# A change to a kernel

A Trainium2 kernel in Tile. Each change is traced through the code before it is run; then its result is given, and at the end why.

## The kernel

This version passes the check below. Lines that stand in the diff are not repeated here, as marked.

~~~python
from contextlib import ExitStack
import concourse.bass as bass
import concourse.tile as tile
from concourse import mybir
from concourse.masks import make_identity
from concourse._compat import with_exitstack
F32 = mybir.dt.float32
BF16 = mybir.dt.bfloat16
AF = mybir.ActivationFunctionType
ALU = mybir.AluOpType
AX = mybir.AxisListType
P = 128
T = 512
NST = 16
NTAP = 4
RANK = 8
GROUP = 16
HEAD = 64
@with_exitstack
def kernel_body(
    ctx: ExitStack,
    tc: tile.TileContext,
    x: bass.AP,
    norm_g: bass.AP,
    norm_b: bass.AP,
    in_w: bass.AP,
    conv_w: bass.AP,
    conv_b: bass.AP,
    xp_w: bass.AP,
    dt_w: bass.AP,
    dt_b: bass.AP,
    a_log: bass.AP,
    d_par: bass.AP,
    op_w: bass.AP,
    proj_w: bass.AP,
    proj_b: bass.AP,
    skip: bass.AP,
    wqk: bass.AP,
    wv: bass.AP,
    b_qkv: bass.AP,
    w_out: bass.AP,
    b_out: bass.AP,
    out: bass.AP,
):
    nc = tc.nc
    B, C, L = x.shape
    NC = C // P
    NT = L // T
    DI = conv_b.shape[0]
    NH = DI // P
    SUB = T // P
    LANE = 32
    NP = 3 * LANE
    BLK = 32
    KS = P // BLK
    NQ = NST // KS
    NJ = P // BLK
# ... lines 58 to 72 stand in the diff
        return xt
    def load_x(b, t, why):
        return load(cols(x, b)[:, :, t * T : (t + 1) * T], f"x{why}_{b}_{t}")
    ident = const.tile([P, P], F32, tag="ident", name="ident")
    make_identity(nc, ident)
    ones_c = const.tile([P, P], F32, tag="ones_c", name="ones_c")
    nc.vector.memset(ones_c, 1.0 / C)
    grp = const.tile([P, P // GROUP, GROUP], F32, tag="grp", name="grp")
    nc.gpsimd.memset(grp, 1.0 / GROUP)
    nc.gpsimd.affine_select(
        out=grp, in_=grp, compare_op=ALU.is_ge, fill=0.0, base=0,
        pattern=[[-GROUP, P // GROUP], [0, GROUP]], channel_multiplier=1,
    )
    nc.gpsimd.affine_select(
        out=grp, in_=grp, compare_op=ALU.is_ge, fill=0.0, base=GROUP - 1,
        pattern=[[GROUP, P // GROUP], [0, GROUP]], channel_multiplier=-1,
    )
    grp = grp.rearrange("p g i -> p (g i)")
    sel = const.tile([NP, NQ, KS, BLK], BF16, tag="sel", name="sel")
    for i in range(3):
        r = slice(i * LANE, (i + 1) * LANE)
        nc.vector.tensor_copy(
            sel[r].rearrange("p q k i -> p (q k) i"),
            ident[r, i * LANE : i * LANE + NST].unsqueeze(2).to_broadcast([LANE, NST, BLK]),
        )
    sel = sel.rearrange("p q k i -> p q (k i)")
    fold = const.tile([P, BLK], F32, tag="fold", name="fold")
    for k in range(KS):
        r = slice(k * BLK, (k + 1) * BLK)
        nc.vector.tensor_copy(fold[r, :], ident[r, r])
    eps = const.tile([P, 1], F32, tag="eps", name="eps")
    nc.vector.memset(eps, 1e-5)
    mhalf = const.tile([P, NC], F32, tag="mhalf", name="mhalf")
    nc.vector.memset(mhalf, -0.5)
    def column(v, n, name):
        t = const.tile([P, n], F32, tag=name, name=name)
        nc.scalar.dma_start(t, v.rearrange("(c p) -> p c", p=P))
        return t
    def rows(v, t, queue=nc.scalar):
        queue.dma_start(t, v.rearrange("(c p) f -> p c f", p=P))
        return t
    def const_rows(v, name):
        return rows(v, const.tile([P, v.shape[0] // P, v.shape[1]], F32, tag=name, name=name))
    w_cv = const.tile([P, NTAP, DI], F32, tag="w_cv", name="w_cv")
    w_x = wk.tile([P, DI], F32, tag="bx", name="w_x", bufs=3)
    nc.scalar.dma_start(w_x, in_w[:, 0:DI])
    conv_bc = wk.tile([P, NTAP, DI], F32, tag="h", name="conv_bc", bufs=2)
    nc.scalar.dma_start(conv_bc, conv_w.partition_broadcast(P))
    nc.vector.tensor_tensor(w_cv, conv_bc, w_x.unsqueeze(1).to_broadcast([P, NTAP, DI]), ALU.mult)
    w_z = const.tile([P, DI], F32, tag="w_z", name="w_z")
    nc.scalar.dma_start(w_z, in_w[:, DI : 2 * DI])
    cb = column(conv_b, NH, "cb")
    w_xp = const.tile([P, NH, NP + RANK + NST], F32, tag="w_xp", name="w_xp")
    nc.vector.memset(w_xp, 0.0)
    for i in range(3):
        nc.scalar.dma_start(
            w_xp[:, :, i * LANE : i * LANE + NST],
            xp_w[:, RANK + NST : RANK + 2 * NST].rearrange("(c p) f -> p c f", p=P),
        )
    nc.scalar.dma_start(
        w_xp[:, :, NP:], xp_w[:, 0 : RANK + NST].rearrange("(c p) f -> p c f", p=P)
    )
    w_dt = const.tile([RANK, DI], F32, tag="w_dt", name="w_dt")
    nc.scalar.dma_start(w_dt, dt_w)
    dtb = column(dt_b, NH, "dtb")
    dpar = column(d_par, NH, "dpar")
    g_sb = column(norm_g, NC, "g_sb")
    b_sb = column(norm_b, NC, "b_sb")
    a_sb = const_rows(a_log, "a_sb")
    w_op = const_rows(op_w, "w_op")
    sk = const.tile([P, 1], F32, tag="sk", name="sk")
    nc.scalar.dma_start(sk, skip.partition_broadcast(P))
    w_pr = const_rows(proj_w, "w_pr")
    pb = column(proj_b, NC, "pb")
    w_qk = const_rows(wqk, "w_qk")
    bqk = const.tile([NP, 2 * C], BF16, tag="bqk", name="bqk")
    b_all = wk.tile([NP, 2 * C], F32, tag="bx", name="b_all", bufs=3)
    nc.scalar.dma_start(b_all, b_qkv[0 : 2 * C].partition_broadcast(NP))
    bv = column(b_qkv[2 * C : 3 * C], NC, "bv")
    bo = column(b_out, NC, "bo")
    def parts3(parts, rest, src, mid, low):
        r1, r2 = slice(LANE, 2 * LANE), slice(2 * LANE, 3 * LANE)
        nc.vector.tensor_tensor(rest, src, parts, ALU.subtract)
        low.tensor_copy(parts[r1, :], rest[r1, :])
        low.tensor_copy(mid[r2, :], rest[r2, :])
        low.tensor_tensor(parts[r2, :], rest[r2, :], mid[r2, :], ALU.subtract)
    b_mid = wk.tile([NP, 2 * C], BF16, tag="mid", name="b_mid", bufs=1)
    nc.vector.tensor_copy(bqk, b_all)
    parts3(bqk, b_all, b_all, b_mid, nc.vector)
    a_k = const.tile([P, NH, KS, NQ], F32, tag="a_k", name="a_k")
    nc.scalar.activation(a_k, a_sb.rearrange("p e (q k) -> p e k q", k=KS), AF.Exp)
    nc.vector.tensor_scalar(a_k, a_k, -1.0, None, ALU.mult)
    a_t = const.tile([P, NH, NJ, NQ], F32, tag="a_t", name="a_t")
    for k in range(KS):
        for j in range(NJ):
            nc.sync.dma_start(
                a_t[k * BLK : (k + 1) * BLK, :, j, :], a_k[j * BLK : (j + 1) * BLK, :, k, :]
            )
# ... lines 171 to 177 stand in the diff
        nc.vector.tensor_tensor(pb[:, o : o + 1], pb[:, o : o + 1], pw[:, 0:1], ALU.add)
    for c in range(NC):
        nc.vector.tensor_scalar(w_pr[:, c, :], w_pr[:, c, :], g_sb[:, c : c + 1], None, ALU.mult)
    def stats_tile(name):
        return small.tile([P, NC, NT, 6], F32, tag="stats", name=name)
    def stats_end(stats, name):
        mv = small.tile([P, NC, 2], F32, tag="mv", name=f"mv_{name}")
        for c in range(NC):
            nc.vector.bn_aggr(mv[:, c, :], stats[:, c, :, :].rearrange("p t s -> p (t s)"))
# ... lines 187 to 193 stand in the diff
        nc.vector.tensor_tensor(dev, cm, gm, ALU.subtract)
# ... lines 195 to 201 stand in the diff
        off = small.tile([P, NC], F32, tag="off", name=f"off_{name}", bufs=4)
        ngm = small.tile([P, NC], F32, tag="ngm", name=f"ngm_{name}", bufs=4)
        nc.vector.tensor_scalar(ngm, gm, -1.0, None, ALU.mult)
        nc.vector.tensor_tensor(off, ngm, gr, ALU.mult)
        return gr, off, ngm
    def group_norm(dst, xt, norm):
        gr, off, _ = norm
        for c in range(NC):
            nc.scalar.activation(
# ... lines 211 to 465 stand in the diff
                        if c % 2:
                            yield
                    nc.scalar.activation(qk[:, j * C : (j + 1) * C], pq, AF.Relu)
# ... lines 469 to 487 stand in the diff
            r = slice(i * HEAD, (i + 1) * HEAD)
            nc.vector.tensor_reduce(nrm[r, :], kq[r, :, r], AX.X, ALU.add)
        nc.vector.tensor_scalar(nrm, nrm, 1e-6, None, ALU.add)
        nc.vector.reciprocal(nrm, nrm)
        for i in range(P // HEAD):
            r = slice(i * HEAD, (i + 1) * HEAD)
            nc.vector.tensor_tensor(
                kqn[r, :, r], kq[r, :, r],
                nrm[r, :].unsqueeze(2).to_broadcast([HEAD, NC, HEAD]), ALU.mult,
            )
        yield
# ... lines 499 to 513 stand in the diff
                if p % 2:
                    yield
            nc.scalar.activation(m3[:, m, :], pm, AF.Copy, scale=gr[:, m : m + 1])
        ob = small.tile([P, NC], F32, tag="ob", name=f"ob_{b}")
# ... lines 518 to 529 stand in the diff
            nc.vector.tensor_tensor(ob[:, o : o + 1], pm[:, 0:1], bo[:, o : o + 1], ALU.add)
            yield
        for o in range(NC):
            r = slice(o * P, (o + 1) * P)
            nc.vector.tensor_tensor(m3[:, o, r], m3[:, o, r], ident, ALU.add)
        for t in range(NT):
            x1 = load(x1s[t], f"xb_{b}_{t}")
            yield
# ... lines 538 to 555 stand in the diff
            pass
    def input_norm(b):
        stats = stats_tile(f"st0_{b}")
        yield from stats0(stats, b)
# ... lines 560 to 629 stand in the diff
    import concourse.tile as _tile
    from concourse import mybir as _mybir
    from concourse.bass_utils import run_bass_kernel_spmd as _run
    a = {k: _np.asarray(v) for k, v in inputs.items()}
    x = a["x"]
    n_b, n_c, hh, ww = x.shape
    l0 = {k[8:]: v for k, v in a.items() if k.startswith("L0_conv_")}
    l1 = {k[8:]: v for k, v in a.items() if k.startswith("L1_conv_")}
    heads = n_c // HEAD
    laid = {
        "x": x.reshape(n_b, n_c, hh * ww),
        "norm_g": l0["norm_g"],
        "norm_b": l0["norm_b"],
        "in_w": l0["in_proj_w"].T,
        "conv_w": l0["conv_w"].T,
        "conv_b": l0["conv_b"],
        "xp_w": l0["x_proj_w"].T,
        "dt_w": l0["dt_proj_w"].T,
        "dt_b": l0["dt_proj_b"],
        "a_log": l0["A_log"],
        "d_par": l0["D_param"],
        "op_w": l0["out_proj_w"].T,
        "proj_w": l0["proj_w"].T,
        "proj_b": l0["proj_b"],
        "skip": l0["skip_scale"],
        "wqk": l1["w_qkv"][: 2 * n_c].T,
        "wv": l1["w_qkv"][2 * n_c :],
        "b_qkv": l1["b_qkv"],
        "w_out": l1["w_out"].reshape(n_c, HEAD, heads).transpose(2, 1, 0).reshape(n_c, n_c),
        "b_out": l1["b_out"],
    }
    nc = _bacc.Bacc("TRN2", target_bir_lowering=False, num_devices=1)
    arrays, args = {}, []
    for name, v in laid.items():
        v = _np.ascontiguousarray(v)
        arrays[f"in_{name}_dram"] = v
        args.append(
            nc.dram_tensor(f"in_{name}_dram", v.shape, _mybir.dt.from_np(v.dtype), kind="ExternalInput").ap()
        )
    args.append(
        nc.dram_tensor("out_0_dram", (n_b, n_c, hh * ww), _mybir.dt.from_np(_np.dtype("float32")), kind="ExternalOutput").ap()
    )
    with _tile.TileContext(nc) as tc:
        kernel_body(tc, *args)
    r = _run(nc, [arrays], core_ids=[0])
    return r.results[0]["out_0_dram"].reshape(n_b, n_c, hh, ww)
~~~

## The check

Each version is built for the chip and then run in the instruction-level simulator with its race detector on. The run must end, and the outputs must be finite and agree with the reference within bounds. A version can fail by a data race, a semaphore race, a deadlock, NaN or inf, wrong values, a read of memory that it has not written, or a refusal by the build. The simulator fills memory that was never written with NaN and refuses most reads of bytes that still belong to an earlier tile. Tile gives a tile its slot at its first write; tiles of one tag take their slots in the order in which the code first writes them, while other ready work may be reordered; a deadlock over slots is found when the kernel is built. The race detector takes semaphore waits and drains, with what follows from them, as order. Queue order serves between TensorE's matmuls and transposes, except in the row-tile case below; on another engine it does not order a compute instruction's write after an earlier compute instruction's read, whatever the distance. It also counts as data races, when nothing orders them, two engines on one PSUM bank and 32-partition quadrant, reads included; two matmuls from different row tiles of one tiling mode into one bank and quadrant; and two Pool instructions in which different Q7 cores both read or both write the same 16 partitions, the cores being counted from each operand's start partition. A wait on an engine's compute instruction covers its earlier compute instructions. Most reads of SBUF or PSUM bytes last written under another tensor's name are refused, padding included.

## Change 1, to the kernel above

~~~diff
--- before.py
+++ after.py
@@ -58,15 +58,20 @@
     const = ctx.enter_context(tc.tile_pool(name="const", bufs=1))
     small = ctx.enter_context(tc.tile_pool(name="small", bufs=2))
     wk = ctx.enter_context(tc.tile_pool(name="wk", bufs=2))
+    LEAD = 2
     dram = ctx.enter_context(tc.tile_pool(name="dram", bufs=2, space=bass.MemoryType.DRAM))
-    ps_y = ctx.enter_context(tc.tile_pool(name="ps_y", bufs=NH, space=bass.MemoryType.PSUM))
+    ps_y = ctx.enter_context(tc.tile_pool(name="ps_y", bufs=1, space=bass.MemoryType.PSUM))
     ps_c = ctx.enter_context(tc.tile_pool(name="ps_c", bufs=1, space=bass.MemoryType.PSUM))
-    ps_d = ctx.enter_context(tc.tile_pool(name="ps_d", bufs=NH, space=bass.MemoryType.PSUM))
-    ps_w = ctx.enter_context(tc.tile_pool(name="ps_w", bufs=3, space=bass.MemoryType.PSUM))
+    ps_d = ctx.enter_context(tc.tile_pool(name="ps_d", bufs=LEAD, space=bass.MemoryType.PSUM))
+    ps_w = ctx.enter_context(tc.tile_pool(name="ps_w", bufs=4, space=bass.MemoryType.PSUM))
     def work_bank(name):
         return ps_w.tile([P, T], F32, tag="w", name=name)
     def cols(v, b):
         return v[b].rearrange("(c p) l -> p c l", p=P)
+    def mm(out_, lhsT, rhs, **how):
+        work["mm"] += (0.25 if rhs.dtype == BF16 else 1.0) * rhs.shape[-1] / T
+        nc.tensor.matmul(out_, lhsT, rhs, **how)
+    work = {"mm": 0.0}
     def load(src, name):
         xt = wk.tile([P, NC, T], F32, tag="x", name=name, bufs=3)
         nc.sync.dma_start(xt, src)
@@ -171,7 +176,7 @@
     for o in range(NC):
         pw = work_bank(f"pw_{o}")
         for c in range(NC):
-            nc.tensor.matmul(
+            mm(
                 pw[:, 0:1], w_pr[:, c, o * P : (o + 1) * P], b_sb[:, c : c + 1],
                 start=(c == 0), stop=(c == NC - 1),
             )
@@ -187,7 +192,7 @@
         cm = small.tile([P, NC], F32, tag="cm", name=f"cm_{name}")
         nc.vector.tensor_copy(cm, mv[:, :, 0])
         pm = work_bank(f"pm_{name}")
-        nc.tensor.matmul(pm[:, 0:NC], grp, cm, start=True, stop=True)
+        mm(pm[:, 0:NC], grp, cm, start=True, stop=True)
         gm = small.tile([P, NC], F32, tag="gm", name=f"gm_{name}")
         nc.vector.tensor_copy(gm, pm[:, 0:NC])
         dev = small.tile([P, NC], F32, tag="dev", name=f"dev_{name}")
@@ -195,7 +200,7 @@
         nc.vector.tensor_tensor(dev, dev, dev, ALU.mult)
         nc.vector.tensor_tensor(dev, dev, mv[:, :, 1], ALU.add)
         pv = work_bank(f"pv_{name}")
-        nc.tensor.matmul(pv[:, 0:NC], grp, dev, start=True, stop=True)
+        mm(pv[:, 0:NC], grp, dev, start=True, stop=True)
         gr = small.tile([P, NC], F32, tag="gr", name=f"gr_{name}", bufs=4)
         nc.vector.tensor_scalar(gr, pv[:, 0:NC], 1e-5, None, ALU.add)
         nc.gpsimd.tensor_tensor(gr, gr, mhalf, ALU.pow)
@@ -211,255 +216,245 @@
                 dst[:, c, :], xt[:, c, :], AF.Identity,
                 bias=off[:, c : c + 1], scale=gr[:, c : c + 1],
             )
+            if c % 2:
+                yield
     def bc(v, n):
         return v.unsqueeze(1).to_broadcast([P, n, v.shape[-1]])
     def layer_norm(v, name, gained):
         mu = work_bank(f"mu_{name}")
         for c in range(NC):
-            nc.tensor.matmul(mu, ones_c, v[:, c, :], start=(c == 0), stop=(c == NC - 1))
+            mm(mu, ones_c, v[:, c, :], start=(c == 0), stop=(c == NC - 1))
             if c % 2:
                 yield
         nc.vector.tensor_tensor(v, v, bc(mu, NC), ALU.subtract)
         yield
         var = work_bank(f"var_{name}")
-        for c in range(NC):
-            sq = wk.tile([P, T], F32, tag="sq", name=f"sq_{name}_{c}")
-            nc.scalar.activation(sq, v[:, c, :], AF.Square)
-            nc.tensor.matmul(var, ones_c, sq, start=(c == 0), stop=(c == NC - 1))
+        sqs = []
+        for c in range(NC + 2):
+            if c < NC:
+                sqs.append(wk.tile([P, T], F32, tag="sq", name=f"sq_{name}_{c}", bufs=4))
+                nc.scalar.activation(sqs[c], v[:, c, :], AF.Square)
+            if c >= 2:
+                mm(var, ones_c, sqs[c - 2], start=(c == 2), stop=(c == NC + 1))
             if c % 2:
                 yield
-        rs = wk.tile([P, T], F32, tag="sq", name=f"rs_{name}")
+        rs = wk.tile([P, T], F32, tag="sq", name=f"rs_{name}", bufs=4)
         nc.scalar.activation(rs, var, AF.Ln, bias=eps)
         nc.scalar.activation(var, rs, AF.Exp, scale=-0.5)
         yield
+        nc.vector.tensor_tensor(v, v, bc(var, NC), ALU.mult)
+        yield
         if gained:
             for c in range(NC):
-                nc.vector.scalar_tensor_tensor(
-                    v[:, c, :], v[:, c, :], g_sb[:, c : c + 1], var, ALU.mult, ALU.mult
+                nc.scalar.activation(
+                    v[:, c, :], v[:, c, :], AF.Identity,
+                    bias=b_sb[:, c : c + 1], scale=g_sb[:, c : c + 1],
                 )
-                nc.scalar.activation(v[:, c, :], v[:, c, :], AF.Identity, bias=b_sb[:, c : c + 1])
-        else:
-            nc.vector.tensor_tensor(v, v, bc(var, NC), ALU.mult)
-        yield
-    def normed(xn, prev, b, t, norm):
+                if c % 2:
+                    yield
+    def normed(xn, pad, prev_pad, b, t, norm):
         body = xn[:, :, NTAP - 1 : NTAP - 1 + T]
         nc.sync.dma_start(body, cols(x, b)[:, :, t * T : (t + 1) * T])
         yield
-        if prev is None:
+        if prev_pad is None:
             nc.gpsimd.memset(xn[:, :, 0 : NTAP - 1], 0.0)
         else:
-            nc.gpsimd.tensor_copy(xn[:, :, 0 : NTAP - 1], prev[:, :, T : T + NTAP - 1])
-        group_norm(body, body, norm)
-        yield
+            nc.gpsimd.tensor_copy(xn[:, :, 0 : NTAP - 1], prev_pad)
+        yield from group_norm(body, body, norm)
         yield from layer_norm(body, f"a_{b}_{t}", True)
+        nc.gpsimd.tensor_copy(pad, xn[:, :, T : T + NTAP - 1])
     def projected(ym, stats, x1, b, t):
         nm = f"{b}_{t}"
+        yield from layer_norm(ym, f"b_{nm}", False)
         xt = load_x(b, t, "r")
-        yield from layer_norm(ym, f"b_{nm}", False)
         for o in range(NC):
             pp = work_bank(f"pp_{nm}_{o}")
             for c in range(NC):
-                nc.tensor.matmul(
+                mm(
                     pp, w_pr[:, c, o * P : (o + 1) * P], ym[:, c, :],
                     start=(c == 0), stop=(c == NC - 1),
                 )
-                if c == 1:
+                if c % 2:
                     yield
             nc.vector.scalar_tensor_tensor(
                 xt[:, o, :], pp, pb[:, o : o + 1], xt[:, o, :], ALU.add, ALU.add
             )
             nc.vector.bn_stats(stats[:, o, t, :], xt[:, o, :])
-            yield
         nc.sync.dma_start(x1, xt)
-    stretch = {"from": 0, "after": None}
-    def close_stretch(behind):
-        order = mybir.DependencyInfo(mybir.DependencyClass.NoSync, mybir.DependencyReason.DATA)
-        traced = list(nc.cur_bb.bb.instructions)
-        for i in traced[stretch["from"] :]:
-            if i.engine != mybir.EngineType.Activation or i is behind:
-                continue
-            if stretch["after"] is not None and i is not stretch["after"]:
-                tc.add_manual_dep(i, stretch["after"].name, order, reason="stretch")
-            if behind is not None:
-                tc.add_manual_dep(behind, i.name, order, reason="stretch")
-        stretch["from"] = len(traced)
-    def silu(v):
-        ins = nc.scalar.activation(v, v, AF.Silu).ins
-        close_stretch(ins)
-        back = nc.scalar.preload_act_table_set("natural_log_exp_and_others")
-        back = getattr(back, "ins", back)
-        tc.add_manual_dep(
-            back, ins.name,
-            mybir.DependencyInfo(mybir.DependencyClass.NoSync, mybir.DependencyReason.DATA),
-            reason="stretch",
-        )
-        stretch["after"] = back
-    def front_tiles(nm):
-        return {
-            n: wk.tile([rows_, *shape], dt_, tag=n, name=f"{n}_{nm}")
-            for n, rows_, shape, dt_ in (
-                ("xz", P, (2, NH, T), F32),
-                ("parts", NP, (T,), BF16),
-            )
-        }
-    def front(f, xn, c, nm):
-        xz, parts = f["xz"], f["parts"]
-        both = wk.tile([P, 2, NH, T], F32, tag="dt", name=f"dt_{nm}", bufs=1)
-        dt, dtx = both[:, 0], both[:, 1]
-        xc, sz = f["xc"], f["sz"] = xz[:, 0], xz[:, 1]
+    def inputs(f, xn, c, nm):
+        xz = f["xz"] = wk.tile([P, 2, NH, T], F32, tag="xz", name=f"xz_{nm}", bufs=3)
+        pc = [None] * NH
         for e in range(NH):
-            pc = work_bank(f"pc_{nm}_{e}")
+            pc[e] = work_bank(f"pc_{nm}_{e}")
             for k in range(NTAP):
-                nc.tensor.matmul(
-                    pc, w_cv[:, k, e * P : (e + 1) * P], xn[:, c, k : k + T],
+                mm(
+                    pc[e], w_cv[:, k, e * P : (e + 1) * P], xn[:, c, k : k + T],
                     start=(k == 0), stop=(k == NTAP - 1),
                 )
-                if k == 1:
-                    yield
-            nc.scalar.activation(xc[:, e, :], pc, AF.Identity, bias=cb[:, e : e + 1])
-            pz = work_bank(f"pz_{nm}_{e}")
-            nc.tensor.matmul(
-                pz, w_z[:, e * P : (e + 1) * P], xn[:, c, NTAP - 1 : NTAP - 1 + T],
+            yield
+            nc.scalar.activation(xz[:, 0, e, :], pc[e], AF.Identity, bias=cb[:, e : e + 1])
+        pz = [None] * NH
+        for e in range(NH):
+            pz[e] = work_bank(f"pz_{nm}_{e}")
+            mm(
+                pz[e], w_z[:, e * P : (e + 1) * P], xn[:, c, NTAP - 1 : NTAP - 1 + T],
                 start=True, stop=True,
             )
-            nc.scalar.copy(sz[:, e, :], pz)
-            yield
-        silu(xz)
-        yield
-        pd = work_bank(f"pd_{nm}")
+            yield
+            nc.scalar.copy(xz[:, 1, e, :], pz[e])
+    def time_banks(f, nm):
+        f["pt"] = [work_bank(f"pt_{nm}_{e}") for e in range(NH)]
         for e in range(NH):
-            nc.tensor.matmul(
-                pd[0 : NP + RANK + NST, :], w_xp[:, e, :], xc[:, e, :],
-                start=(e == 0), stop=(e == NH - 1),
-            )
-        dtr = wk.tile([RANK + NST, T], F32, tag="dtr", name=f"dtr_{nm}", bufs=1)
-        nc.scalar.copy(dtr, pd[NP : NP + RANK + NST, :])
-        b_rows = dram.tile([NST, T], F32, tag="b_rows", name=f"b_rows_{nm}")
-        nc.sync.dma_start(b_rows, dtr[RANK:, :])
-        f["b_rows"] = b_rows
-        nc.scalar.copy(parts, pd[0:NP, :])
-        w = wk.tile([P, NH, T], F32, tag="w", name=f"w_{nm}", bufs=1)
-        mid = wk.tile([NP, T], BF16, tag="mid", name=f"mid_{nm}", bufs=1)
-        parts3(parts, w[0:NP, 0, :], pd[0:NP, :], mid, nc.gpsimd)
-        yield
+            mm(f["pt"][e], w_dt[:, e * P : (e + 1) * P], f["dtr"][0:RANK, :], start=True, stop=True)
+    def time_steps(f, nm):
+        both = f["both"] = wk.tile([P, 2, NH, T], F32, tag="dt", name=f"dt_{nm}", bufs=1)
         for e in range(NH):
-            pt = work_bank(f"pt_{nm}_{e}")
-            nc.tensor.matmul(
-                pt, w_dt[:, e * P : (e + 1) * P], dtr[0:RANK, :], start=True, stop=True
-            )
-            nc.scalar.activation(dt[:, e, :], pt, AF.Softplus, bias=dtb[:, e : e + 1])
-        nc.gpsimd.tensor_tensor(dtx, dt, xc, ALU.mult)
-        f["d_rows"] = []
-        for v in range(2):
-            d_rows = dram.tile([P, NH, T], F32, tag=f"d_rows{v}", name=f"d_rows{v}_{nm}")
-            nc.sync.dma_start(d_rows, both[:, v])
-            f["d_rows"].append(d_rows)
-        yield
-        spread(f, 0, nm)
-        yield
+            nc.scalar.activation(
+                both[:, 0, e, :], f["pt"][e], AF.Softplus, bias=dtb[:, e : e + 1]
+            )
+    def to_rows(f, v, nm):
+        if v:
+            nc.gpsimd.tensor_tensor(f["both"][:, 1], f["both"][:, 0], f["xz"][:, 0], ALU.mult)
+        d_rows = dram.tile([P, NH, T], F32, tag=f"d_rows{v}", name=f"d_rows{v}_{nm}")
+        nc.sync.dma_start(d_rows, f["both"][:, v])
+        f["d_rows", v] = d_rows
     def spread(f, e, nm):
         d = wk.tile([P, 2, NJ, T], F32, tag="d_all", name=f"d_all_{nm}_{e}")
         for v in range(2):
-            src = f["d_rows"][v].rearrange("(j i) e t -> i e j t", i=BLK)[:, e]
+            src = f["d_rows", v].rearrange("(j i) e t -> i e j t", i=BLK)[:, e]
             for k in range(KS):
                 nc.sync.dma_start(d[k * BLK : (k + 1) * BLK, v], src)
         f["d_all", e] = d
-    def recurrence(f, st, c, first, nm, before, behind):
-        JJ = NJ // 2
-        def b_row(e, q):
-            got = wk.tile([P, T], F32, tag="b_all", name=f"b_all_{nm}_{e}_{q}", bufs=4)
-            for k in range(KS):
-                nc.sync.dma_start(
-                    got[k * BLK : (k + 1) * BLK, :],
-                    f["b_rows"][q * KS + k, :].partition_broadcast(BLK),
-                )
-            return got
-        def c_row(e, q):
-            c_all = ps_c.tile([P, T], F32, tag="c", name=f"c_all_{nm}_{e}_{q}")
-            nc.tensor.matmul(c_all, sel[:, q, :], f["parts"], start=True, stop=True)
-            return c_all
-        groups = [(e, q) for e in range(NH) for q in range(NQ)]
-        b_all = {g: b_row(*g) for g in groups[:NQ]}
-        c_all = c_row(*groups[0])
-        ys = []
-        for n, (e, q) in enumerate(groups):
-            if n == 1:
-                spread(f, 1, nm)
-            if n == NQ - 1:
-                b_all.update({g: b_row(*g) for g in groups[NQ:]})
-            d = f["d_all", e]
-            chs = []
-            for jj in range(JJ):
-                k2 = f"{nm}_{e}_{q}_{jj}"
-                js = slice(jj * 2, jj * 2 + 2)
-                bx = wk.tile([P, 2, T], F32, tag="bx", name=f"bx_{k2}", bufs=3)
-                nc.gpsimd.tensor_tensor(bx, d[:, 1, js, :], bc(b_all[e, q], 2), ALU.mult)
-                h = wk.tile([P, 2, T], F32, tag="h", name=f"h_{k2}", bufs=2)
-                for i in range(2):
-                    j = jj * 2 + i
-                    dA = ps_d.tile([P, T], F32, tag="dA", name=f"dA_{k2}_{i}")
-                    nc.scalar.activation(dA, d[:, 0, j, :], AF.Exp, scale=a_t[:, e, j, q : q + 1])
-                    nc.vector.tensor_tensor_scan(
-                        h[:, i, :], dA, bx[:, i, :],
-                        0.0 if first else st[:, c, e, q, j : j + 1], ALU.mult, ALU.add,
-                    )
-                nc.gpsimd.tensor_copy(st[:, c, e, q, js], h[:, :, T - 1])
-                nc.vector.tensor_tensor(bx, h, bc(c_all, 2), ALU.mult)
-                chs.append(bx)
-                if n == 0 and jj == 0:
-                    before()
-                if jj < JJ - 1:
-                    behind()
-            if n + 1 < len(groups):
-                c_all = c_row(*groups[n + 1])
-            if q == 0:
-                ys.append(ps_y.tile([P, T], F32, tag="y", name=f"y_{nm}_{e}"))
-            for jj in range(JJ):
-                for i in range(2):
-                    r = slice((jj * 2 + i) * BLK, (jj * 2 + i + 1) * BLK)
-                    nc.tensor.matmul(
-                        ys[e][r, :], fold, chs[jj][:, i, :], start=(q == 0), stop=(q == NQ - 1)
-                    )
-            behind()
-        return ys
-    def gated(ys, f, xn, ym, c, nm):
-        xc, sz = f["xc"], f["sz"]
+    def mixers(f, nm):
+        pd = work_bank(f"pd_{nm}")
         for e in range(NH):
-            nc.vector.scalar_tensor_tensor(
-                xc[:, e, :], xc[:, e, :], dpar[:, e : e + 1], ys[e], ALU.mult, ALU.add
-            )
-        nc.gpsimd.tensor_tensor(sz, sz, xc, ALU.mult)
-        po = work_bank(f"po_{nm}")
+            mm(
+                pd[0 : NP + RANK + NST, :], w_xp[:, e, :], f["xz"][:, 0, e, :],
+                start=(e == 0), stop=(e == NH - 1),
+            )
+        yield
+        dtr = f["dtr"] = wk.tile([RANK + NST, T], F32, tag="dtr", name=f"dtr_{nm}", bufs=1)
+        nc.scalar.copy(dtr, pd[NP : NP + RANK + NST, :])
+        b_rows = f["b_rows"] = dram.tile([NST, T], F32, tag="b_rows", name=f"b_rows_{nm}", bufs=3)
+        nc.sync.dma_start(b_rows, dtr[RANK:, :])
+        parts = f["parts"] = wk.tile([NP, T], BF16, tag="parts", name=f"parts_{nm}", bufs=3)
+        nc.scalar.copy(parts, pd[0:NP, :])
+        yield
+        rest_ = wk.tile([P, T], F32, tag="sq", name=f"w_{nm}", bufs=4)[0:NP, :]
+        r1, r2 = slice(LANE, 2 * LANE), slice(2 * LANE, 3 * LANE)
+        nc.vector.tensor_tensor(rest_, pd[0:NP, :], parts, ALU.subtract)
+        yield
+        mid = wk.tile([NP, T], BF16, tag="mid", name=f"mid_{nm}", bufs=1)
+        nc.gpsimd.tensor_copy(parts[r1, :], rest_[r1, :])
+        nc.gpsimd.tensor_copy(mid[r2, :], rest_[r2, :])
+        yield
+        nc.gpsimd.tensor_tensor(parts[r2, :], rest_[r2, :], mid[r2, :], ALU.subtract)
+    JJ = NJ // 2
+    SLOTS = NH * NQ * JJ
+    def place(g):
+        n, r = divmod(g, SLOTS)
+        e, r = divmod(r, NQ * JJ)
+        return n, e, *divmod(r, JJ)
+    b_all, c_all, dAs, bxs, hs, ys = {}, {}, {}, {}, {}, {}
+    def b_row(g):
+        n, e, q, _ = place(g)
+        got = wk.tile([P, T], F32, tag="b_all", name=f"b_all_{g}", bufs=3)
+        for k in range(KS):
+            nc.sync.dma_start(
+                got[k * BLK : (k + 1) * BLK, :],
+                fs[n]["b_rows"][q * KS + k, :].partition_broadcast(BLK),
+            )
+        b_all[g // JJ] = got
+    def c_row(g):
+        n, e, q, _ = place(g)
+        got = ps_c.tile([P, T], F32, tag="c", name=f"c_all_{g}")
+        mm(got, sel[:, q, :], fs[n]["parts"], start=True, stop=True)
+        c_all[g // JJ] = got
+    def decay(k):
+        n, e, q, jj = place(k // 2)
+        j = jj * 2 + k % 2
+        dAs[k] = ps_d.tile([P, T], F32, tag="dA", name=f"dA_{k}")
+        nc.scalar.activation(
+            dAs[k], fs[n]["d_all", e][:, 0, j, :], AF.Exp, scale=a_t[:, e, j, q : q + 1]
+        )
+    def drive(g):
+        n, e, q, jj = place(g)
+        bxs[g] = wk.tile([P, 2, T], F32, tag="bx", name=f"bx_{g}", bufs=3)
+        nc.gpsimd.tensor_tensor(
+            bxs[g], fs[n]["d_all", e][:, 1, jj * 2 : jj * 2 + 2, :], bc(b_all[g // JJ], 2), ALU.mult
+        )
+    def slot(g, last, in_scan, after):
+        n, e, q, jj = place(g)
+        b, t, c = steps[n]
+        js = slice(jj * 2, jj * 2 + 2)
+        if g:
+            keep(g - 1)
+        if g % JJ and g + 5 < last:
+            b_row(g + 5)
+        if g + 1 < last:
+            drive(g + 1)
+        h = hs[g] = wk.tile([P, 2, T], F32, tag="h", name=f"h_{g}", bufs=2)
+        for i in range(2):
+            j = jj * 2 + i
+            nc.vector.tensor_tensor_scan(
+                h[:, i, :], dAs.pop(2 * g + i), bxs[g][:, i, :],
+                0.0 if t == 0 else st[b][:, c, e, q, j : j + 1], ALU.mult, ALU.add,
+            )
+            if 2 * g + i + LEAD < 2 * last:
+                decay(2 * g + i + LEAD)
+        in_scan()
+        nc.vector.tensor_tensor(bxs[g], h, bc(c_all[g // JJ], 2), ALU.mult)
+        if g % JJ and g + 1 < last:
+            c_row(g + 1)
+        if q == 0 and jj == 0:
+            ys[n, e] = ps_y.tile([P, T], F32, tag="y", name=f"y_{n}_{e}")
+        for i in range(2):
+            r = slice((jj * 2 + i) * BLK, (jj * 2 + i + 1) * BLK)
+            mm(ys[n, e][r, :], fold, bxs[g][:, i, :], start=(q == 0), stop=(q == NQ - 1))
+        work["mm"] -= 1
+        del bxs[g]
+        after()
+    def keep(g):
+        n, e, q, jj = place(g)
+        b, _, c = steps[n]
+        nc.gpsimd.tensor_copy(st[b][:, c, e, q, jj * 2 : jj * 2 + 2], hs.pop(g)[:, :, T - 1])
+    def with_d(f, n, e):
+        xc = f["xz"][:, 0, e, :]
+        nc.vector.scalar_tensor_tensor(xc, xc, dpar[:, e : e + 1], ys.pop((n, e)), ALU.mult, ALU.add)
+    def gate(f, e):
+        nc.gpsimd.tensor_tensor(f["xz"][:, 1, e, :], f["xz"][:, 1, e, :], f["xz"][:, 0, e, :], ALU.mult)
+    def out_proj(f, nm):
+        f["po"] = work_bank(f"po_{nm}")
         for e in range(NH):
-            nc.tensor.matmul(po, w_op[:, e, :], sz[:, e, :], start=(e == 0), stop=(e == NH - 1))
-        nc.vector.scalar_tensor_tensor(
-            ym[:, c, :], xn[:, c, NTAP - 1 : NTAP - 1 + T], sk, po, ALU.mult, ALU.add
-        )
+            mm(f["po"], w_op[:, e, :], f["xz"][:, 1, e, :], start=(e == 0), stop=(e == NH - 1))
+    def with_skip(f, xn, c):
+        v = xn[:, c, NTAP - 1 : NTAP - 1 + T]
+        nc.vector.scalar_tensor_tensor(v, v, sk, f["po"], ALU.mult, ALU.add)
     def stats0(stats, b):
         for t in range(NT):
             xt = load_x(b, t, "s")
             yield
             for c in range(NC):
                 nc.vector.bn_stats(stats[:, c, t, :], xt[:, c, :])
-            yield
+                if c % 2:
+                    yield
     def attention(b, x1s, norm):
         kq = wk.tile([P, NC, P], F32, tag="kq", name=f"kq_{b}", bufs=1)
         for t in range(NT):
             gn = load(x1s[t], f"xa_{b}_{t}")
             yield
-            group_norm(gn, gn, norm)
-            yield
+            yield from group_norm(gn, gn, norm)
             for u in range(SUB):
                 nm = f"{b}_{t}_{u}"
                 qk = wk.tile([P, 2 * C], F32, tag="qk", name=f"qk_{nm}", bufs=1)
                 for j in range(2):
                     pq = work_bank(f"pq_{nm}_{j}")
-                    nc.tensor.matmul(
+                    mm(
                         pq, sel[:, 0, 0:1].to_broadcast([NP, P]), bqk[:, j * C : (j + 1) * C],
                         start=True, stop=False,
                     )
                     for c in range(NC):
-                        nc.tensor.matmul(
+                        mm(
                             pq, gn[:, c, u * P : (u + 1) * P], w_qk[:, c, j * C : (j + 1) * C],
                             start=False, stop=(c == NC - 1),
                         )
@@ -469,19 +464,19 @@
                 yield
                 pk = work_bank(f"pk_{nm}").rearrange("p (c d) -> p c d", c=NC)
                 for p in range(NC):
-                    nc.tensor.matmul(
+                    mm(
                         pk[:, p, :], qk[:, p * P : (p + 1) * P],
                         qk[:, C + p * P : C + (p + 1) * P],
                         start=(p == 0), stop=(p == NC - 1), skip_group_check=True,
                     )
+                yield
                 if t == 0 and u == 0:
                     nc.vector.tensor_copy(kq, pk)
                 else:
                     nc.vector.tensor_tensor(kq, pk, kq, ALU.add)
-                yield
         w_o = rows(w_out, wk.tile([P, NC, C], F32, tag="x", name=f"w_o_{b}", bufs=3), nc.sync)
         w_v = rows(wv, wk.tile([P, NC, C], F32, tag="x", name=f"w_v_{b}", bufs=3), nc.sync)
-        kqn = wk.tile([P, NC, P], F32, tag="kqn", name=f"kqn_{b}", bufs=1)
+        kqn = wk.tile([P, NC, P], F32, tag="sq", name=f"kqn_{b}", bufs=4)
         nc.gpsimd.memset(kqn, 0.0)
         nrm = small.tile([P, NC], F32, tag="nrm", name=f"nrm_{b}")
         for i in range(P // HEAD):
@@ -499,15 +494,16 @@
         m2 = wk.tile([P, NC, C], F32, tag="x", name=f"m2_{b}", bufs=3)
         for p in range(NC):
             pm = work_bank(f"pm2_{b}_{p}")
-            nc.tensor.matmul(pm, kqn[:, p, :], w_o[:, p, :], start=True, stop=True)
+            mm(pm, kqn[:, p, :], w_o[:, p, :], start=True, stop=True)
+            yield
             nc.scalar.copy(m2[:, p, :], pm)
-            yield
+        yield
         gr, _, ngm = norm
         m3 = wk.tile([P, NC, C], F32, tag="m3", name=f"m3_{b}", bufs=1)
         for m in range(NC):
             pm = work_bank(f"pm3_{b}_{m}")
             for p in range(NC):
-                nc.tensor.matmul(
+                mm(
                     pm, w_v[:, p, m * P : (m + 1) * P], m2[:, p, :],
                     start=(p == 0), stop=(p == NC - 1),
                 )
@@ -518,12 +514,12 @@
         for o in range(NC):
             pm = work_bank(f"pob_{b}_{o}")
             for p in range(NC):
-                nc.tensor.matmul(
+                mm(
                     pm[:, 0:1], m2[:, p, o * P : (o + 1) * P], bv[:, p : p + 1],
                     start=(p == 0), stop=False,
                 )
             for m in range(NC):
-                nc.tensor.matmul(
+                mm(
                     pm[:, 0:1], m3[:, m, o * P : (o + 1) * P], ngm[:, m : m + 1],
                     start=False, stop=(m == NC - 1),
                 )
@@ -538,18 +534,20 @@
             for o in range(NC):
                 pp = work_bank(f"pr_{b}_{t}_{o}")
                 for m in range(NC):
-                    nc.tensor.matmul(
+                    mm(
                         pp, m3[:, m, o * P : (o + 1) * P], x1[:, m, :],
                         start=(m == 0), stop=(m == NC - 1),
                     )
-                    if m == 1:
+                    if m % 2:
                         yield
-                res = wk.tile([P, T], F32, tag="res", name=f"res_{b}_{t}_{o}")
+                res = wk.tile([P, T], F32, tag="sq", name=f"res_{b}_{t}_{o}", bufs=4)
                 nc.scalar.activation(res, pp, AF.Identity, bias=ob[:, o : o + 1])
                 nc.sync.dma_start(cols(out, b)[:, o, t * T : (t + 1) * T], res)
-                yield
     steps = [(b, t, c) for b in range(B) for t in range(NT) for c in range(NC)]
-    xn, ym, fs, ends = {}, {}, {}, {}
+    N = len(steps)
+    names = [f"{b}_{t}_{c}" for b, t, c in steps]
+    fs = [{} for _ in steps]
+    xn, pads = {}, {}
     norms, stats1, x1s, st = {}, {}, {}, {}
     def run(pieces):
         for _ in pieces:
@@ -560,70 +558,133 @@
         norms[b] = stats_end(stats, f"a{b}")
         yield
     def tile_norm(b, t):
-        xn[b, t] = wk.tile([P, NC, NTAP - 1 + T], F32, tag="xn", name=f"xn_{b}_{t}")
-        yield from normed(xn[b, t], xn[b, t - 1] if t else None, b, t, norms[b])
-    def ready(n):
-        b, t, c = steps[n]
-        fs[n] = front_tiles(f"{b}_{t}_{c}")
-        yield from front(fs[n], xn[b, t], c, f"{b}_{t}_{c}")
-    def end(n):
-        if n < 0:
-            return
-        b, t, c = steps[n]
-        if c == 0:
-            ym[b, t] = wk.tile([P, NC, T], F32, tag="ym", name=f"ym_{b}_{t}", bufs=1)
-        gated(ends.pop(n), fs.pop(n), xn[b, t], ym[b, t], c, f"{b}_{t}_{c}")
+        xn[b, t] = wk.tile([P, NC, NTAP - 1 + T], F32, tag="xn", name=f"xn_{b}_{t}", bufs=3)
+        pads[b, t] = small.tile([P, NC, NTAP - 1], F32, tag="pad", name=f"pad_{b}_{t}")
+        yield from normed(
+            xn[b, t], pads[b, t], pads[b, t - 1] if t else None, b, t, norms[b]
+        )
     def leave(b, t):
         if t == 0:
             stats1[b] = stats_tile(f"st1_{b}")
             x1s[b] = [
-                dram.tile([P, NC, T], F32, tag="x1", name=f"x1_{b}_{i}", bufs=2 * NT)
+                dram.tile([P, NC, T], F32, tag="x1", name=f"x1_{b}_{i}", bufs=3 * NT)
                 for i in range(NT)
             ]
-        yield from projected(ym.pop((b, t)), stats1[b], x1s[b][t], b, t)
+        ym = xn[b, t][:, :, NTAP - 1 : NTAP - 1 + T]
+        yield from projected(ym, stats1[b], x1s[b][t], b, t)
         if t == NT - 1:
+            yield
             norms[b, 1] = stats_end(stats1[b], f"b{b}")
-            yield
-    def attend(b):
-        yield from attention(b, x1s[b], norms[b, 1])
+            rest.append(attention(b, x1s[b], norms[b, 1]))
+            yield
+    def step_inputs(n):
+        b, t, c = steps[n]
+        return inputs(fs[n], xn[b, t], c, names[n])
+    def silu(n):
+        nc.scalar.activation(fs[n]["xz"], fs[n]["xz"], AF.Silu)
+    late, rest, light = [], [], []
+    def one(queue):
+        while queue:
+            if next(queue[0], queue) is not queue:
+                return True
+            queue.pop(0)
+        return False
     run(input_norm(0))
     run(tile_norm(0, 0))
-    run(ready(0))
-    late, rest = [], []
-    for n, (b, t, c) in enumerate(steps):
-        nxt = ready(n + 1) if n + 1 < len(steps) else iter(())
-        if c == 0 and n:
-            late.append(leave(b, t - 1) if t else leave(b - 1, NT - 1))
-        if c == 1 and (t + 1 < NT or b + 1 < B):
-            late.append(tile_norm(b, t + 1) if t + 1 < NT else tile_norm(b + 1, 0))
-        if c == 0 and t == 0:
-            if b + 1 < B:
-                rest.append(input_norm(b + 1))
-            if b:
-                rest.append(attend(b - 1))
-        if t == 0 and c == 0:
-            st[b] = wk.tile([P, NC, NH, NQ, NJ], F32, tag="st", name=f"st_{b}")
-        def behind():
-            next(nxt, None)
-            for queue in (late, rest):
-                while queue:
-                    if next(queue[0], queue) is not queue:
+    st[0] = wk.tile([P, NC, NH, NQ, NJ], F32, tag="st", name="st_0")
+    for n in range(2):
+        run(step_inputs(n))
+        silu(n)
+    run(mixers(fs[0], names[0]))
+    time_banks(fs[0], names[0])
+    time_steps(fs[0], names[0])
+    for v in range(2):
+        to_rows(fs[0], v, names[0])
+    spread(fs[0], 0, names[0])
+    run(mixers(fs[1], names[1]))
+    nc.scalar.preload_act_table_set("natural_log_exp_and_others")
+    for g in range(0, 3 * JJ, JJ):
+        b_row(g)
+    c_row(0)
+    drive(0)
+    for k in range(LEAD):
+        decay(k)
+    with tc.manual_schedule():
+        credit = 0.0
+        for n, (b, t, c) in enumerate(steps):
+            f, nm = fs[n], names[n]
+            before = fs[n - 1] if n else None
+            nxt = fs[n + 1] if n + 1 < N else None
+            front = step_inputs(n + 2) if n + 2 < N else iter(())
+            mix = mixers(fs[n + 2], names[n + 2]) if n + 2 < N else iter(())
+            if c == 0 and (t + 1 < NT or b + 1 < B):
+                late.append(tile_norm(b, t + 1) if t + 1 < NT else tile_norm(b + 1, 0))
+            if c == 0 and t == 0 and b + 1 < B:
+                light.append(input_norm(b + 1))
+                st[b + 1] = wk.tile([P, NC, NH, NQ, NJ], F32, tag="st", name=f"st_{b + 1}")
+            if c == 2:
+                while late and (b, t + 1) in xn and late[0].__name__ == "tile_norm":
+                    one(late)
+            for s in range(SLOTS):
+                def in_scan():
+                    if s == 0 and before is not None:
+                        with_d(before, n - 1, 1)
+                    if s == SLOTS // 2:
+                        with_d(f, n, 0)
+                def after():
+                    nonlocal credit
+                    start = work["mm"]
+                    if s == 1:
+                        spread(f, 1, nm)
+                        if before is not None:
+                            gate(before, 1)
+                    if s == 2 and before is not None:
+                        out_proj(before, names[n - 1])
+                    if s < 5:
+                        next(front, None)
+                    if s == 4 and nxt is not None:
+                        time_banks(nxt, names[n + 1])
+                    if s == 3 and before is not None:
+                        pb_, pt_, pc_ = steps[n - 1]
+                        with_skip(before, xn[pb_, pt_], pc_)
+                        if pc_ == NC - 1:
+                            late.append(leave(pb_, pt_))
+                    if s == 5 and nxt is not None:
+                        nc.scalar.preload_act_table_set("softplus")
+                        time_steps(nxt, names[n + 1])
+                        nc.scalar.preload_act_table_set("natural_log_exp_and_others")
+                    if s == 10 and n + 2 < N:
+                        silu(n + 2)
+                        nc.scalar.preload_act_table_set("natural_log_exp_and_others")
+                    if s == 6 and nxt is not None:
+                        to_rows(nxt, 0, names[n + 1])
+                        to_rows(nxt, 1, names[n + 1])
+                    if s == 9:
+                        gate(f, 0)
+                        if nxt is not None:
+                            spread(nxt, 0, names[n + 1])
+                    if s >= 11:
+                        next(mix, None)
+                    if s in (5, 10):
+                        one(light)
+                        credit = 0.0
                         return
-                    queue.pop(0)
-        ends[n] = recurrence(
-            fs[n], st[b], c, t == 0, f"{b}_{t}_{c}", lambda: end(n - 1), behind
-        )
-        run(nxt)
-        if c == 2:
-            while late:
-                run(late.pop(0))
-        if t == NT - 1 and c == NC - 1:
-            while rest:
-                run(rest.pop(0))
-    end(len(steps) - 1)
-    run(leave(B - 1, NT - 1))
-    run(attend(B - 1))
-    close_stretch(None)
+                    credit = min(credit + 3.2 - (work["mm"] - start), 3.2)
+                    for queue in (late, rest):
+                        if credit > 0:
+                            start = work["mm"]
+                            one(queue)
+                            credit -= work["mm"] - start
+                slot(n * SLOTS + s, N * SLOTS, in_scan, after)
+            fs[n - 1].clear() if n else None
+        keep(N * SLOTS - 1)
+    with_d(fs[N - 1], N - 1, 1)
+    gate(fs[N - 1], 1)
+    out_proj(fs[N - 1], names[N - 1])
+    with_skip(fs[N - 1], xn[B - 1, NT - 1], NC - 1)
+    late.append(leave(B - 1, NT - 1))
+    while late or rest:
+        one(late) or one(rest)
 def kernel(**inputs):
     import numpy as _np
     import concourse.bacc as _bacc
~~~

### Trace

1. Hunks in order.
- Pools: `ps_y` NH to 1 bank, `ps_d` NH to `LEAD`=2, `ps_w` 3 to 4. A counting wrapper `mm`.
- pw, pm and pv matmuls go through `mm`.
- `group_norm` becomes a generator. `layer_norm` uses tag `sq` with 4 bufs, its Square one stage ahead of its matmul. `normed` saves a `pad` tile. `projected` works on the `xn` body.
- `front` is split into `inputs` (tag `xz`, 3 bufs), `mixers`, `time_banks`, `time_steps`, `to_rows` and `spread`. The recurrence becomes `slot(g)` with `decay`, `drive`, `keep`, `b_row`, `c_row`. `ym` is gone and `with_skip` writes into `xn`.
- Attention: `kqn` and `res` move to tag `sq`; some yields move.
- Driver: `x1` has 3*NT bufs, `xn` 3. The steps loop sits in `tc.manual_schedule()`, with fixed places for the pieces.

2. PSUM. The old pools give NH + 1 + NH + 3, so NH=2 at 8 banks. The new ones give 1+1+2+4 = 8. Each tile is [128,512] fp32, 2 KiB. Fits.

3. SBUF, in bytes per partition, with C=512 (NC=4). In `wk`: x 24576, bx 12288, h 8192, mid 2048, sq 8192, xz 24576, dt 8192, dtr 2048, parts 3072, d_all 32768, b_all 6144, kq 2048, qk 4096, m3 8192, xn 3*8256=24768, st 1024. The sum is 172224. `const` comes to about 38176. `small` is about 896 + 192*NT. For NT=2 the total is 211680, and for NT=8 it is 212832, against about 208 KiB. It is tight, but inside for those sizes.

4. Scan buffers. Slot g pops `dAs` 2g and 2g+1 and calls `decay(2g+i+2)` after each scan, so two `dA` banks suffice. `c_row(g+1)` at odd g follows the multiply that reads the only c bank. Is the y bank free at slot 8? `with_d(f, n, 0)` sits in `in_scan` at s=8, before the new y is written. At s=0 `with_d(before, n - 1, 1)` does the same. These close.

5. `b_all` with 3 bufs: groups 0, 1, 2 are loaded first. Slot 1 calls `b_row(6)`, and group 0's last reader is `drive(1)` in slot 0. At s=11, `b_row(g+5)` reads the next step's `b_rows`, written by `mixers` one iteration earlier. `d_all`: (n+1,0) is written at s=9, and (n,0) was last read for slot 7. (n,1) is written at s=1, after (n-1,1) ended at slot 15. Closed.

6. Values. The pad is `xn[:, :, T : T + NTAP - 1]`, the last three body columns, copied before `with_skip` overwrites the body. `with_skip` for step n-1 runs at s=3 of n, after that channel's conv was issued at n-3. `keep(g-1)` stores the state before the next tile reads it. `mixers` needs five calls, s=11..15, and has five. The conv inputs need five calls, s=0..4, and have five.

7. Is the next tile normalised before `step_inputs(n+2)` at c=2? `tile_norm` takes about 14 calls of `one(late)`, and c=0 and c=1 give up to 28. `norms[b+1]` needs 7 light calls at NT=2, and 8 are there. It holds for that size; the shape is not printed.

8. Now tag `xz`, 3 bufs. At iteration n the tiles of n and n+1 are live. Is the tile of n-1 finished when n+2 is first written? `inputs` first does the pc[0] matmuls and yields, which is s=0. On the second call, s=1, it runs `nc.scalar.activation(xz[:, 0, e, :], pc[e], ...)`, the first write of xz(n+2). The last readers of xz(n-1) are `gate(before, 1)` at s=1 and `out_proj(before, names[n - 1])` at s=2, whose matmuls read `f["xz"][:, 1, e, :]`. So at n=1, s=1, xz(0), xz(1) and xz(2) hold the three slots and xz(3) asks for a fourth, before the last reader of xz(0) has been issued. In n=0 there is no earlier tile, so it first occurs at n=1.

9. Can another engine's progress resolve this? ScalarE is in order, so its activation of pc[0] would wait for the `po` matmuls. For these, slot 2's scans need dA 4 and 5, issued in slot 1 before that activation, so the scan path alone does not close the loop. If the engines are walked independently, the first occurrence could get through.

10. The banks have to be counted too. While that activation is held, pc[0] keeps its `w` bank and pc[1], computed at s=1, has the second. `late` holds one bank across a yield (mu, var or pp), and `rest` holds one (pq, for example, whose Relu comes one step later on the held ScalarE). That is four. `out_proj` at s=2 then asks for a fifth, `work_bank(f"po_...")`. po needs pc[0]'s bank, pc[0] is released by the activation, and the activation waits for po's matmuls. This is a cycle even with engines walked independently, once a norm or projection overlaps attention. Attention enters `rest` after `leave` of the last tile and stays there for dozens of slots, so overlap is the ordinary case if there is more than one batch. The batch count is not printed.

11. Without the xz hold, `w` peaks at exactly four: at s=2 pc[1], po, late, rest; at s=4 pt0, pt1, late, rest. That budget has no bank for an activation that is held back.

12. Tag `x`, 3 bufs: `w_o`, `w_v` and `m2` take all three while `projected` or `stats0` may hold another. At NT=2 the phases come out nearly apart by count. It is a second possible slot cycle, not settled from the printed lines. `sq` has a like case, with kqn, `w_{nm}` and three squares live.

13. Weighing. No wrong value, stale read or race was found. The slot order is wrong for `xz` by one slot position: the first write is at s=1 and the last old reader at s=2, inside an ordered region. If the order is taken as written, it is met at n=1 on every run; otherwise it is met through the `w` banks under overlap. The remaining doubt is how the manual region assigns slots. The forecast is a deadlock over slots, found at build.

Verdict before the run: it deadlocks (chance of passing: 36 in 100).

### Result

The version deadlocked.

~~~text
DeadlockException: Deadlock detected!
Tile xz_1_2_0_14531 (needed by I-14567, InstActivation from kernel.py::295) is waiting for a slot of tag 'xz' of pool 'wk' (bufs=3); all of that tag's slots are held by xz_1_1_1_13304, xz_1_1_2_13692, xz_1_1_3_14105.
Tile po_1_1_1_14586 (needed by I-14587, InstMatmult from kernel.py::73) is waiting for a slot of tag 'w' of pool 'ps_w' (bufs=4); all of that tag's slots are held by pc_1_2_0_0_14532, pc_1_2_0_1_14568, pp_1_0_1_14513, pq_0_1_1_1_14486.
Tile b_all_618_14637 (needed by I-14638, InstDMACopy from kernel.py::363) is waiting for a slot of tag 'b_all' of pool 'wk' (bufs=3); all of that tag's slots are held by b_all_612_14491, b_all_614_14538, b_all_616_14593.
If the tiles on a line above must be live at the same time, raise bufs= for their tag or give some of them another tag.
  line 733, in kernel: with _tile.TileContext(nc) as tc:
~~~

## Trying a fix

Steps 8 and 10 found it: xz_1_2_0 waits on ScalarE for the slot of xz_1_1_1, whose last reader, po_1_1_1's matmul, lacks a bank beside pc_1_2_0_0, pc_1_2_0_1, pp_1_0_1 and pq_0_1_1_1. The projection must precede the front's second call.

~~~diff
--- before.py
+++ after.py
@@ -639,5 +639,5 @@
                         if before is not None:
                             gate(before, 1)
-                    if s == 2 and before is not None:
+                    if s == 1 and before is not None:
                         out_proj(before, names[n - 1])
                     if s < 5:
~~~

At s=1 the order becomes gate, po matmuls, then xz's first write. The banks are pc[0], po, one late and one rest; pc[1] follows pc[0]'s release. At s=3 po and pz[1] make four again. The risk is tag x: w_o, w_v and m2 fill it. Recounting credits with NT=8, as the message's numbers imply, puts them near n=55 to 56, between two projections, so a pass is likelier than a hidden second deadlock. Chance of passing: 77 in 100.

The patched version passed the check.

The run confirms the cause and that four `w` banks suffice; the patched version was not run on a chip. The one-line patch cures the fault and drops no part of the change. It gives up a slot of room between `gate(before, 1)` and the `po` matmuls on TensorE. Starting `front` one slot later would also put the `po` matmuls ahead of the `xz` write, but the banks at s=4 would have to be counted again, and that was not run. The pass does not prove the forecast's credit count.

## Why change 1 failed

By the check's rules, a tile gets its slot at its first write, and a tag's tiles take slots in code order. So a displaced tile's last reader must be able to run without anything behind that write. Before the change, `before()` in the first group called `end(n - 1)`, with all of `gated`, ahead of the first `behind()`, and nothing advanced the next `front` to its `xz` write before that call.

On a chip. The build stops while the instructions are being ordered, so no program exists and nothing reaches a chip.

The trace in hindsight. Step 8 found the inverted pair, and step 10 decided it with the exact four banks. Step 9 left open whether ScalarE's hold alone would stop the build. The result settles it: n=1 got through, and the stop came at n = 38, with batch 0's attention overlapping batch 1's tiles. Step 10 rested on an unprinted batch count; names with batch 1 supply it. Step 12 argued from a guessed NT=2, while 38 = 4·NT + 6 gives NT = 8. Its doubts over tags `x` and `sq` name tiles that the patched version still has, and that version passed; step 3's sum, 212832 bytes at NT=8, fitted.

To carry over. When a software pipeline is re-placed slot by slot, compare for each rotating tag the place of the new tile's first write with the last read of the tile it displaces, and then count the slots of other tags, here the PSUM banks, which that late reader needs while the writer's in-order engine is held.
